# A change to a kernel

A Trainium2 kernel in raw Bass. Each change is traced through the code before it is run; then its result is given, and at the end why.

## The inputs

From the reference program:

~~~python
kernel_name = 'mk_gnn_resnorm_d1_gnn_r8_3a8f78'
_drawn_inputs = setup_inputs
def setup_inputs(seed: int=0):
    np.random.seed(seed)
    _w = jnp.asarray
    def _rec_inputs():
        import jax
        import jax.numpy as jnp
        _gk = jax.random.key(seed)
        x = -8.776e-05 + 1 * jax.random.normal(jax.random.fold_in(_gk, 1), (6250, 256), jnp.float32)
        _s = jax.random.randint(jax.random.fold_in(_gk, 2), (100000,), 0, 6250, jnp.int32)
        _d = jax.random.randint(jax.random.fold_in(_gk, 3), (100000,), 0, 6250, jnp.int32)
        _loop = jnp.arange(6250, dtype=jnp.int32)
        src = jnp.concatenate([_s, _d, _loop])
        dst = jnp.concatenate([_d, _s, _loop])
        _o = jnp.argsort(dst, stable=True)
        src = src[_o]
        dst = dst[_o]
        edge_type_16 = jax.random.randint(jax.random.fold_in(_gk, 12), (206250,), 0, 16, jnp.int32)
        edge_weight1 = jax.random.uniform(jax.random.fold_in(_gk, 13), (206250, 1), jnp.float32, 0.0, 0.999998)
        return (x, src, dst, edge_type_16, edge_weight1)
    x, src, dst, edge_type_16, edge_weight1 = _rec_inputs()
    def _L0_gnn_setup():
        import jax, jax.numpy as jnp
        import numpy as np
        N_NODES = 2500
        N_EDGES = 40000
        NUM_RELS = 16
        IN_FEAT = 256
        OUT_FEAT = 256
        key = jax.random.key(seed)
        k_h, k_w, k_n, k_s, k_d, k_r = jax.random.split(key, 6)
        h = jax.random.normal(k_h, (N_NODES, IN_FEAT), dtype=jnp.float32)
        weight = jax.random.normal(k_w, (NUM_RELS, IN_FEAT, OUT_FEAT), dtype=jnp.float32)
        norm = jax.random.uniform(k_n, (N_EDGES, 1), dtype=jnp.float32)
        src = jax.random.randint(k_s, (N_EDGES,), 0, N_NODES, dtype=jnp.int32)
        dst = jax.random.randint(k_d, (N_EDGES,), 0, N_NODES, dtype=jnp.int32)
        rel_type = jax.random.randint(k_r, (N_EDGES,), 0, NUM_RELS, dtype=jnp.int32)
        return {'h': h, 'weight': weight, 'norm': norm, 'src': src, 'dst': dst, 'rel_type': rel_type}
    _L0_gnn_all = _L0_gnn_setup()
    _L0_gnn_in = {k: v for k, v in _L0_gnn_all.items() if k in ('weight',)}
    del _L0_gnn_all
    return {'x': x, 'src': src, 'dst': dst, 'edge_type_16': edge_type_16, 'edge_weight1': edge_weight1, 'L0_gnn_weight': _L0_gnn_in['weight']}
def setup_inputs(seed=0):
    import zlib
    import numpy as np
    out = dict(_drawn_inputs(seed))
    spreads = {}
    factors = {}
    for name, (base, spread) in spreads.items():
        noise = np.random.default_rng([zlib.crc32(name.encode()), seed]).standard_normal(out[name].shape)
        drawn = base * np.exp(spread * noise) if base else spread * noise
        out[name] = jnp.asarray(drawn.astype(out[name].dtype))
    for name, factor in factors.items():
        out[name] = (out[name] * factor).astype(out[name].dtype)
    return out
~~~

## The kernel

This version passes the check below. Parts that the changes do not touch are left out, as marked.

~~~python
from collections import namedtuple
from contextlib import ExitStack
from itertools import count
from math import ceil, sqrt
import concourse.bass as bass
from concourse import mybir
ALU = mybir.AluOpType
ACT = mybir.ActivationFunctionType
AX_X = mybir.AxisListType.X
F32 = mybir.dt.float32
F32R = mybir.dt.float32r
I32 = mybir.dt.int32
P = 128
EPS = 1e-5
SB = 128
UNIT = 1
SPREAD = 3.9
def windows(nodes, edges):
    degree = edges / nodes
    sigma = sqrt(degree)
    tiles = ceil((degree * SB + SPREAD * sigma * sqrt(SB)) / P)
    spans = []
    for b in range(0, SB, UNIT):
        first = degree * b - SPREAD * sigma * sqrt(b)
        last = degree * (b + UNIT) + SPREAD * sigma * sqrt(b + UNIT)
        spans.append((max(0, int(first // P)), min(tiles - 1, int(last // P))))
    found = []
# ... lines 28 to 31 left out
def part_windows(degree, nodes, tiles):
    sigma = sqrt(degree)
    found = []
    for j in range(tiles):
        hit = [b for b in range(nodes)
               if max(0, degree * b - SPREAD * sigma * sqrt(b)) // P <= j
               <= min(tiles - 1, (degree * (b + 1) + SPREAD * sigma * sqrt(b + 1) + P - 1) // P)]
        if hit:
            found.append((hit[0], hit[-1] + 1))
    return found
Step = namedtuple("Step", "row column first end parts")
def build(nc, x, src, dst, rel, norm, weight, out):
    N, F = x.shape
    E = src.shape[0]
    R = weight.shape[0]
    KH = F // P
    NB = ceil(N / SB)
    LAST = N - (NB - 1) * SB
    WIN = windows(N, E)
    CT = len(WIN)
    CE = CT * P
    GN = 512 // R
    GROUPS = SB // GN
    OPEN = 2
    RING = 11
    PARTS = ceil(N / GN)
    PT = 10
    BT = GROUPS * PT
    PART_EDGES = PT * P
    SHARED = 6
    DEGREE = E / N
    WMAX = max(end - first for first, end in WIN) * R
    FIRST_ENDS = (4, 9, 13, 17, 22, 26, 30, 34)
    SROW = 330
    SROWS = E // SROW
    SP = 125
    SC = SROWS // SP
    PACK = 125
    BOUNDS = PARTS - GROUPS
    HALF = BOUNDS // 2
    FIRST_AT, TOTAL_AT = 16, 212
    PAD_DST = 1 << 19
    assert FIRST_ENDS[-1] == CT - 1 <= BT - 1 and GROUPS % OPEN == 0 and PARTS == GROUPS * NB
    assert SROWS * SROW == E and SP * SC == SROWS and 2 * HALF == BOUNDS <= 192 and E % PACK == 0
    plan = [[Step(t, t, first, end, [(g, max(first, g * GN), min(end, (g + 1) * GN)) for g in range(GROUPS)
                                     if first < (g + 1) * GN and end > g * GN])
             for t, (first, end) in enumerate(WIN)]]
    for b in range(1, NB):
        steps = []
        for s in range(GROUPS):
            part, base = GROUPS * b + s, GN * s
            if part > GROUPS:
                steps.append(Step(PT * s, BT + s, base - SHARED, base, [(part - 1, base - SHARED, base)]))
            for j, (first, end) in enumerate(part_windows(DEGREE, min(GN, N - GN * part), PT)):
                steps.append(Step(PT * s + j, PT * s + j, base + first, base + end,
                                  [(part, base + first, base + end)]))
        plan.append(steps)
    LAST_TILES = len([1 for step in plan[NB - 1] if step.row >= BT - PT and step.column < BT])
    length = [len(steps) for steps in plan] + [BT, BT]
    start_of = [sum(length[:b]) for b in range(NB + 3)]
    flat = [(b, step) for b in range(NB) for step in plan[b]]
    opens, closes, row_done = {}, {}, {}
    for n, (b, step) in enumerate(flat):
        row_done[b, step.row] = n
        for part, _, _ in step.parts:
            opens.setdefault(part, n)
            closes[part] = n
    ends = [n for n, (b, step) in enumerate(flat)
            if (step.row in FIRST_ENDS if b == 0 else step.column >= BT or step.row % PT == 4) or n == len(flat) - 1]
    ends_before = [sum(1 for end in ends if end < n) for n in range(len(flat))]
    EVAC_LAG = 4
    HELPED = [b for b in range(4, NB - 1) if b % 3 == 1]
    HELPED_ROW = BT - PT + 6
    AT_ONCE = 8
    FETCH = (8, 40, 16, 40, 24)
    SLOTS = 3
    CONVERT, TURN, COPY, KEYS = range(4)
    FIRST_PREPARE = (14, 15, 16, 17)
    SECOND_PREPARE = (1, 2, 4, 6)
    PREPARE = (18, 21, 26, 31)
    AHEAD = 2
    SEEK_ROW, SEEK_GATHER, SEEK_EDGE, SEEK_TURN, SEEK_TABLE, SEEK_COUNTS, SEEK_COPY = 2, 8, 10, 9, 11, 12, 13
    WEIGHTS_AT = {12 + n * 23 // R: n for n in range(R)}
    WEIGHTS_BEFORE = 2
    SURE = 8
    CONFIRM = 3
    PRODUCT_FROM = 6
    NORM_AT = 10
    ENDED_AT, TOTAL_STEP, FLAG_AT = 12, 14, 18
    def products_at(b, t):
        if b == NB - 1:
            return 2 if PRODUCT_FROM <= t < PRODUCT_FROM + KH * R // 2 else 0
        def upto(t):
            return 0 if t < PRODUCT_FROM else ceil(KH * R * (t - PRODUCT_FROM + 1) / (length[b] - PRODUCT_FROM))
        return upto(t) - upto(t - 1)
    DIRECT = 4
    ET = 125
    NT = E // ET
    NR = 125
    NN = N // NR
    assert NT * ET == E and NN * NR == N and KH * P == F and ET <= P
    acc = nc.dram_tensor("acc", [N, F], F32, kind="Internal").ap()
    packed = nc.dram_tensor("packed", [4, E + PART_EDGES], I32, kind="Internal").ap()
    norm_i = norm.rearrange("e a -> (e a)").bitcast(I32)
    with ExitStack() as ctx:
        def sb(name, shape, dt=F32):
            return ctx.enter_context(nc.sbuf_tensor(name, shape, dt))
        fast = ExitStack()
        def sbf(name, shape, dt=F32):
            return fast.enter_context(nc.sbuf_tensor(name, shape, dt))
        def sem(name):
            return ctx.enter_context(nc.semaphore(name))
# ... lines 144 to 148 left out
        bound_col = sb("bound_col", [P, 2])
        sample_i = sb("sample_i", [P, SC], I32)
        sample = sb("sample", [P, SC])
        below = sb("below", [P, SC, BOUNDS])
        hit_row = sb("hit_row", [P, 2])
        hit_row_i = sb("hit_row_i", [P, 2], I32)
        hit_cnt = sb("hit_cnt", [P, 2])
        first_edge = sb("first_edge", [P, 2])
        first_i = sb("first_i", [1, BOUNDS], I32)
        tiles_row = sb("tiles_row", [1, BOUNDS])
        tiles_i = sb("tiles_i", [1, BOUNDS], I32)
        tiles_of = sb("tiles_of", [P, BOUNDS])
        ones_row = sb("ones_row", [1, P])
        pad_i = sb("pad_i", [64, 2, PART_EDGES // 64], I32)
        raw = sb("raw", [BT, 4, P], I32)
        raw_f = sb("raw_f", [BT, 3, P])
        meta = sb("meta", [P, SLOTS, 4, BT])
        idx = sb("idx", [P, SLOTS, BT], I32)
# ... lines 167 to 170 left out
        key_hit = sb("key_hit", [P, BT + GROUPS])
        tile_no = sb("tile_no", [P, PT])
        hits = sb("hits", [P, 1])
        total = sb("total", [P, 1])
        first_base = sb("first_base", [P, CT])
        first_width = sb("first_width", [P, CT])
        win_base = sb("win_base", [P, BT + GROUPS])
        win_width = sb("win_width", [P, BT + GROUPS])
        block_base = sb("block_base", [P, NB + 1])
        col_iota = sb("col_iota", [P, WMAX])
        rows = sb("rows", [P, BT, F])
        spread = sb("spread", [P, RING, WMAX])
        xr = sb("xr", [P, F])
        direct_idx = sb("direct_idx", [P, DIRECT], I32)
        z_rows = sb("z_rows", [P, 3, F])
        z, z_own, z_out = (z_rows[:, n, :] for n in range(3))
# ... lines 187 to 190 left out
        flag_f = sb("flag_f", [1, 1])
        flag_i = sb("flag_i", [1, 1], I32)
        w_raw = sb("w_raw", [P, 2, KH, F])
        w_parts = sbf("w_parts", [P, R, KH, 2, F], F32R)
# ... lines 195 to 197 left out
        w_sb = sb("w_sb", [P, R, KH, F])
        g_src = sb("g_src", [P, 1], I32)
        g_dst = sb("g_dst", [P, 1], I32)
        g_rel = sb("g_rel", [P, 1], I32)
        g_norm = sb("g_norm", [P, 1])
        g_dstf = sb("g_dstf", [P, 1])
# ... lines 204 to 211 left out
        g_eq = sb("g_eq", [P, P])
        g_dup = sb("g_dup", [P, P])
        g_ndup = sb("g_ndup", [P, 1])
        g_to = sb("g_to", [P, 1])
        g_toi = sb("g_toi", [P, 1], I32)
        n_stat = sb("n_stat", [P, 6])
        n_mv = sb("n_mv", [P, 2])
        n_std = sb("n_std", [P, 1])
        n_rstd = sb("n_rstd", [P, 1])
        n_out = sb("n_out", [P, F])
        ps_a = ctx.enter_context(nc.psum_tensor("ps_a", [P, OPEN, KH, GN * R], F32))
        ps_m = ctx.enter_context(nc.psum_tensor("ps_m", [P, 512], F32))
        ps_i = ctx.enter_context(nc.psum_tensor("ps_i", [P, 512], F32))
        ps_z = ctx.enter_context(nc.psum_tensor("ps_z", [P, 2, 512], F32))
        spare = rows[:, CT:BT, :].rearrange("p t f -> p (t f)")
        hit_dst = spare[:, 0:2 * SROW].bitcast(I32).rearrange("p (q e) -> p q e", q=2)
        bound_row, first_tile, first_near = (spare[:, n:n + BOUNDS]
                                             for n in range(2 * SROW, 2 * SROW + 3 * BOUNDS, BOUNDS))
        near_rows = below[:, 0:2, :].rearrange("p c b -> p (c b)")[:, 0:F]
        near_src = below[0:1, 2, 0:P].bitcast(I32)
        hit_cmp = z_rows.rearrange("p n f -> p (n f)")[:, 0:2 * SROW].rearrange("p (q e) -> p q e", q=2)
        ps_f = ps_m[:, 256:512]
        iota = ps_i[:, 0:WMAX]
        ps_t = ps_m[:, 0:KH * P].rearrange("p (k e) -> p k e", k=KH)
        ps_d = ps_z[:, 1, 0:P]
        ps_r = ps_a[:, :, 0, :]
        ps_s = ps_z[:, 0, 0:F]
        general_weights_in = sem("general_weights_in")
        constants_made = sem("constants_made")
        acc_filled = sem("acc_filled")
        general_started = sem("general_started")
        tile_edges_in = sem("tile_edges_in")
        src_rows_in = sem("src_rows_in")
        dst_rows_in = sem("dst_rows_in")
        messages_turned = sem("messages_turned")
        messages_copied = sem("messages_copied")
        relation_multiplied = sem("relation_multiplied")
        relation_added = sem("relation_added")
# ... lines 250 to 280 left out
        spreads_made = sem("spreads_made")
        tiles_summed = sem("tiles_summed")
        a_upper_made = sem("a_upper_made")
        products_made = sem("products_made")
# ... lines 285 to 290 left out
        rows_out = sem("rows_out")
        seek_steps = sem("seek_steps")
        flag_steps = sem("flag_steps")
        blocks_counted = sem("blocks_counted")
        count_ended = sem("count_ended")
        rstd_made = sem("rstd_made")
        key_steps = sem("key_steps")
        window_bases_made = sem("window_bases_made")
        window_widths_made = sem("window_widths_made")
        columns_made = sem("columns_made")
        optional_rows_in = sem("optional_rows_in")
        w_upper_made = sem("w_upper_made")
        w_lower_made = sem("w_lower_made")
        a_lower_made = sem("a_lower_made")
        rows_in = [sem(f"rows_in{n}") for n in range(GROUPS * SURE // 2)]
        late_in = [sem(f"late_in{s}") for s in range(GROUPS)]
        near_src_in = sem("near_src_in")
        near_rows_in = [sem(f"near_rows_in{n}") for n in range(2)]
        weights_in = [sem(f"weights_in{n}") for n in range(2)]
        block = ctx.enter_context(nc.Block())
        G = slice(0, ET)
        def wait(eng, s, b, per, more):
            if b * per + more > 0:
                eng.wait_ge(s, b * per + more)
        def blocks(eng, one):
            for k in range(NB + 2):
                one(k, k < NB, 1 <= k <= NB, 2 <= k)
        def signals(n):
            return ends_before[n] + 1 if n >= 0 else 0
        def prepared(b, t, step):
            if b == 0:
                return [1] if t == FIRST_PREPARE[step] else []
            found = [2] if b == 1 and t == SECOND_PREPARE[step] else []
            if t == PREPARE[step] and 3 <= b + AHEAD < NB:
                found.append(b + AHEAD)
            return found
        evacuated_at = {}
        for part, n in closes.items():
            evacuated_at.setdefault(n, []).append(part)
        def columns(b):
            return CT if b == 0 else BT
        def own_tiles(b):
            return [step.row for step in plan[b] if step.column < BT and not helped(b, step.row)]
        def helped(b, row):
            return b in HELPED and row == HELPED_ROW
        def pair(row):
            return row // PT * (SURE // 2) + row % PT // 2
        def is_late(b, row):
            return row % PT >= SURE or (b == 0 and row == CT - 1)
        upto, so_far = {}, {}
        for b in range(NB):
            for row in own_tiles(b):
                if not is_late(b, row):
                    so_far[pair(row)] = so_far.get(pair(row), 0) + 16
            for row in own_tiles(b):
                upto[b, row] = so_far.get(pair(row), 0)
        def arrives(b, row):
            return late_in[row // PT] if is_late(b, row) else rows_in[pair(row)]
        def arrival(b, row):
            if is_late(b, row):
                return late_in[row // PT], 16 if row == CT - 1 else 32
            return rows_in[pair(row)], upto[b, row]
        def fast_sync(sp):
            def load_edges(b):
                for s in range(GROUPS):
                    n = GROUPS * (b - 1) + s
                    first = sp.value_load(first_i[0:1, n:n + 1], min_val=0, max_val=E)
                    sp.dma_start(raw[PT * s:PT * s + PT, :, :],
                                 packed[:, bass.ds(first, PART_EDGES)].rearrange("a (j p) -> j a p", p=P)).then_inc(
                                     edges_in, 16)
            def open_tile(b):
                if b > HELPED[0]:
                    sp.wait_ge(tiles_summed, signals(row_done[b - 3, HELPED_ROW]))
                n = GROUPS * b - 1
                first = sp.value_load(first_i[0:1, n:n + 1], min_val=0, max_val=E)
                sp.dma_start(near_src[:, :], packed[0:1, bass.ds(first + HELPED_ROW % PT * P, P)]).then_inc(
                    near_src_in, 16)
                sp.wait_ge(near_src_in, 16 * (HELPED.index(b) + 1))
            def fetch_rows(b, chunk):
                tile = next((h for h in HELPED if h - 3 <= b < h), None)
                stage = {(-3, 1): 0, (-2, 0): 1, (-2, 1): 2, (-1, 0): 3, (-1, 1): 4}.get((b - tile, chunk)) if tile else None
                if stage is None:
                    return
                if stage == 0:
                    open_tile(tile)
                for p in range(sum(FETCH[:stage]), sum(FETCH[:stage + 1]), AT_ONCE):
                    _, found = nc.values_load_multi_w_load_instructions(
                        near_src[0:1, p:p + AT_ONCE], engines=[mybir.EngineType.SP], min_val=0, max_val=N - 1)
                    for q, row in enumerate(found):
                        sp.dma_start(near_rows[p + q:p + q + 1, :], x[bass.ds(row, 1), :]).then_inc(
                            near_rows_in[HELPED.index(tile) % 2], 16)
            def raw_left(b):
                sp.wait_ge(edges_converted, b)
                sp.wait_ge(edges_turned, b)
            def load_weights(n):
                if n >= 2:
                    sp.wait_ge(w_lower_made, n - 1)
                sp.dma_start(w_raw[:, n % 2, :, :], weight[n, :, :].rearrange("(k p) n -> p k n", p=P)).then_inc(
                    weights_in[n % 2], 16)
            sp.dma_start(direct_idx[:, :], src[0:DIRECT * P].rearrange("(j p) -> p j", p=P),
                         allow_slow_non_contiguous=True).then_inc(direct_idx_in, 16)
            for a, v in enumerate((src, dst, rel, norm_i)):
                sp.dma_start(raw[0:CT, a, :], v[0:CE].rearrange("(j p) -> j p", p=P)).then_inc(edges_in, 16)
            sp.dma_start(sample_i[0:SP, :], dst.rearrange("(p c e) -> p c e", c=SC, e=SROW)[:, :, 0],
                         allow_slow_non_contiguous=True).then_inc(samples_in, 16)
            sp.dma_start(xr[:, :], x[0:SB, :]).then_inc(own_rows_in, 16)
# ... lines 397 to 407 left out
            load_edges(3)
            for b in range(1, NB):
                if b + 3 < NB:
                    raw_left(b + 3)
                    load_edges(b + 3)
                fetch_rows(b, 0)
                sp.wait_ge(rows_normalised, b)
                rows_of = min(SB, N - b * SB)
                sp.dma_start(out[(b - 1) * SB:b * SB, :], z_out[:, :]).then_inc(rows_out, 16)
                sp.dma_start(xr[0:rows_of, :], x[b * SB:b * SB + rows_of, :]).then_inc(own_rows_in, 16)
                fetch_rows(b, 1)
            sp.wait_ge(rows_normalised, NB)
            EVEN = LAST // 16 * 16
            sp.dma_start(out[(NB - 1) * SB:N - LAST + EVEN, :], z_out[0:EVEN, :]).then_inc(rows_out, 16)
            sp.dma_start(out[N - LAST + EVEN:N, :], z_out[EVEN:LAST, :]).then_inc(rows_out, 16)
            flag = uncounted(sp)
            sp.wait_ge(rows_out, (NB + 1) * 16)
            return flag
        def fast_pool(pool):
            pool.memset(ident[:, :], 0.0).then_inc(constants_made, 1)
# ... lines 428 to 432 left out
            pool.affine_select(out=ident[:, :], in_=ident[:, :], compare_op=ALU.not_equal, fill=1.0,
                               base=0, pattern=[[-1, P]], channel_multiplier=1).then_inc(constants_made, 1)
            pool.iota(tile_no[:, :], [[1, PT]], base=0, channel_multiplier=0,
                      allow_small_or_imprecise_dtypes=True).then_inc(constants_made, 1)
            pool.memset(pad_i[:, 0, :], 0).then_inc(padding_made, 1)
# ... lines 438 to 445 left out
            def gather(b, row, arrived):
                index = direct_idx[:, row:row + 1] if b == 0 and row < DIRECT else idx[:, b % SLOTS, row:row + 1]
                pool.indirect_dma_start(rows[:, row, :], None, x,
                                        bass.IndirectOffsetOnAxis(ap=index, axis=0)).then_inc(arrived, 16)
            def confirm(s):
                pool.wait_ge(late_in[s], gathered[s])
                pool.sem_inc(optional_rows_in, 1)
            def buffers_left(b, row):
                used = [row_done[b - 1, r] for r in range(row, row + 5) if (b - 1, r) in row_done]
                if used:
                    pool.wait_ge(tiles_summed, signals(max(used)))
            def gather_first():
                pool.wait_ge(direct_idx_in, 16)
# ... lines 459 to 493 left out
        def fast_vector(dve):
            seek_step = count(1)
            key_step = count(1)
            def done(ins):
                ins.then_inc(seek_steps, 1)
                dve.wait_ge(seek_steps, next(seek_step))
            def seek_samples():
                dve.wait_ge(samples_in, 16)
                done(dve.tensor_copy(sample[0:SP, :], sample_i[0:SP, :]))
                for c in range(SC):
                    dve.tensor_scalar(below[0:SP, c, :], bound_row[0:SP, :], sample[0:SP, c:c + 1], None,
                                      ALU.is_gt).then_inc(samples_compared, 1)
            B = slice(0, HALF)
            def seek_row():
                dve.wait_ge(samples_counted, 1)
                done(dve.tensor_scalar(hit_row[B, :], ps_f[B, 0:2], -1.0, 0.0, ALU.add, ALU.max))
                dve.tensor_copy(hit_row_i[B, :], hit_row[B, :]).then_inc(hit_row_made, 1)
            def seek_edge():
                dve.wait_ge(hit_row_in, 32)
                for q in range(2):
                    done(dve.tensor_scalar(hit_cmp[B, q, :], hit_dst[B, q, :], bound_col[B, q:q + 1], None, ALU.is_lt))
                    done(dve.reduce_sum(hit_cnt[B, q:q + 1], hit_cmp[B, q, :], axis=AX_X))
                dve.scalar_tensor_tensor(out=first_edge[B, :], in0=hit_row[B, :], scalar=float(SROW),
                                         in1=hit_cnt[B, :], op0=ALU.mult, op1=ALU.add).then_inc(first_edge_made, 1)
            def seek_table():
# ... lines 519 to 522 left out
                done(dve.tensor_scalar(first_near[0:1, :], first_tile[0:1, :], float(-(1 << 23)), None, ALU.add))
                dve.tensor_scalar(first_i[0:1, :], first_near[0:1, :], float(P), None, ALU.mult).then_inc(
                    first_edges_ready, 1)
                done(dve.tensor_tensor(tiles_row[0:1, 0:BOUNDS - 1], first_near[0:1, 1:BOUNDS],
# ... lines 527 to 530 left out
            def seek_copy():
                later = sorted({step.column: step for step in plan[2]}.items())
                for column, step in later:
                    dve.memset(win_base[:, column:column + 1], float(step.first * R - 1)).then_inc(window_bases_made, 1)
                    dve.memset(win_width[:, column:column + 1], float((step.end - step.first) * R)).then_inc(
                        window_bases_made, 1)
                dve.wait_ge(window_bases_made, len(first_runs) + 3 + 2 * len(later))
                dve.wait_ge(tile_counts_spread, 1)
                dve.tensor_copy(tiles_of[:, :], ps_f[:, FIRST_AT:FIRST_AT + BOUNDS]).then_inc(tile_counts_copied, 1)
            def key_done(ins):
                ins.then_inc(key_steps, 1)
                dve.wait_ge(key_steps, next(key_step))
            def count_keys(upto, width, k):
                key_done(dve.tensor_tensor(key_in[:, 0:upto], key[:, k, 0:upto], width[:, :], ALU.is_le))
                key_done(dve.scalar_tensor_tensor(out=key_hit[:, 0:upto], in0=key[:, k, 0:upto], scalar=1.0,
                                                  in1=key_in[:, 0:upto], op0=ALU.is_ge, op1=ALU.mult))
                key_done(dve.reduce_sum(hits[:, :], key_hit[:, 0:upto], axis=AX_X))
                dve.tensor_tensor(total[:, :], total[:, :], hits[:, :], ALU.add).then_inc(blocks_counted, 1)
            def first_keys():
                dve.wait_ge(edges_copied, 1)
                m = meta[:, 0, :, 0:CT]
                dve.tensor_copy(idx[:, 0, 0:CT], m[:, 0, :]).then_inc(keys_made, 1)
                key_done(dve.scalar_tensor_tensor(out=key_a[:, 0:CT], in0=m[:, 1, :], scalar=float(R), in1=m[:, 2, :],
                                                  op0=ALU.mult, op1=ALU.add))
                key_done(dve.scalar_tensor_tensor(out=key[:, 0, 0:CT], in0=key_a[:, 0:CT], scalar=block_base[:, 0:1],
                                                  in1=first_base[:, :], op0=ALU.subtract, op1=ALU.subtract))
                count_keys(CT, first_width, 0)
# ... lines 558 to 580 left out
            def normalise(b):
# ... lines 582 to 594 left out
                dve.tensor_scalar(z_out[:, :], z[:, :], z_mv[:, 0:1], z_rstd[:, :],
                                  ALU.subtract, ALU.mult).then_inc(rows_normalised, 1)
            def lower_part(part):
                b, g = part // GROUPS, part % GROUPS
                for h in range(KH):
                    dve.wait_ge(a_upper_made, KH * part + h + 1)
                    nodes = min(GN, N - GN * part)
                    at_g = slice(g * GN, g * GN + nodes)
                    dve.tensor_tensor(a_lo[:, b % 2, h, :, at_g],
                                      ps_a[:, g % OPEN, h, 0:nodes * R].rearrange("p (n r) -> p r n", r=R),
                                      a_hi[:, b % 2, h, :, at_g].bitcast(F32), ALU.subtract).then_inc(
                                          a_lower_made, 1)
            def tile_block(b, sums, products, rows_):
                for t in range(length[b]):
                    n = start_of[b] + t
                    if b == NB - 2 and t == ENDED_AT:
                        dve.wait_ge(blocks_counted, NB)
                        dve.sem_inc(count_ended, 1)
                    if b == NB - 2 and t == FLAG_AT:
                        dve.wait_ge(flag_steps, 1)
                        dve.tensor_scalar(flag_f[:, :], ps_f[0:1, TOTAL_AT:TOTAL_AT + 1], float(E), None,
                                          ALU.not_equal).then_inc(flag_steps, 1)
                        dve.wait_ge(flag_steps, 2)
                        dve.tensor_copy(flag_i[:, :], flag_f[:, :]).then_inc(flag_steps, 1)
                    if sums:
                        if b == 0 and t in WEIGHTS_AT:
                            w = WEIGHTS_AT[t]
                            dve.wait_ge(w_upper_made, w + 1)
                            dve.tensor_tensor(w_parts[:, w, :, 1, :], w_raw[:, w % 2, :, :],
                                              w_parts[:, w, :, 0, :].bitcast(F32), ALU.subtract).then_inc(w_lower_made, 1)
                        for ahead in prepared(b, t, KEYS):
                            keys(ahead)
                        if b == 0 and t in seek:
                            seek[t]()
                        step = plan[b][t]
                        width = (step.end - step.first) * R
                        if n >= RING:
                            dve.wait_ge(tiles_summed, signals(n - RING))
                        dve.tensor_scalar(spread[:, n % RING, 0:width], iota[:, 0:width],
                                          key[:, b % SLOTS, step.column:step.column + 1],
                                          meta[:, b % SLOTS, 3, step.row:step.row + 1],
                                          ALU.is_equal, ALU.mult).then_inc(spreads_made, 1)
                    for part in evacuated_at.get(n - EVAC_LAG - 1, ()):
                        lower_part(part)
                    if rows_ and t == NORM_AT:
                        normalise(b)
            first_runs = runs([step.first * R for step in plan[0]])
            for base, t0, t1 in first_runs:
                dve.memset(first_base[:, t0:t1], float(base - 1)).then_inc(window_bases_made, 1)
            dve.memset(spare[:, 2 * SROW + BOUNDS:], 0.0).then_inc(window_bases_made, 1)
            dve.memset(total[:, :], 0.0).then_inc(window_bases_made, 1)
            dve.memset(ones_row[:, :], 1.0).then_inc(window_bases_made, 1)
            dve.memset(ones[:, :], 1.0).then_inc(columns_made, 1)
            dve.memset(eps_col[:, :], EPS).then_inc(columns_made, 1)
            dve.wait_ge(window_bases_made, len(first_runs) + 3)
            dve.wait_ge(window_widths_made, len(runs([step.end - step.first for step in plan[0]])))
            dve.wait_ge(constants_made, 6)
            dve.tensor_copy(iota, col_iota[:, :]).then_inc(columns_made, 1)
# ... lines 653 to 657 left out
        def runs(values):
            starts = [n for n, v in enumerate(values) if n == 0 or v != values[n - 1]]
            return [(values[n], n, m) for n, m in zip(starts, starts[1:] + [len(values)])]
        def fast_scalar(act):
            def convert_edges(b):
                wait(act, edges_in, b, 64, 64)
                wait(act, edges_turned, b, 1, 0)
                C = columns(b)
                act.activation(raw_f[0:C, :, :], raw[0:C, 0:3, :], ACT.Copy).then_inc(edges_converted, 1)
            def copy_edges(b):
                k, C = b % SLOTS, columns(b)
                wait(act, edges_turned, b, 1, 1)
                if b >= SLOTS:
                    act.wait_ge(spreads_made, start_of[b - SLOTS + 1])
                act.activation(meta[:, k, :, 0:C], ps_m[:, 0:4 * C].rearrange("p (a t) -> p a t", a=4),
                               ACT.Copy).then_inc(edges_copied, 1)
            def pack_edges():
                for a, v in enumerate((src, dst, rel, norm_i)):
                    act.dma_start(packed[a, 0:E].rearrange("(p e) -> p e", p=PACK),
                                  v.rearrange("(p e) -> p e", p=PACK)).then_inc(edges_packed, 16)
                act.wait_ge(padding_made, 2)
                for a in range(4):
                    act.dma_start(packed[a, E:E + PART_EDGES].rearrange("(p e) -> p e", p=64),
                                  pad_i[:, int(a == 1), :]).then_inc(edges_packed, 16)
            def evacuate(part):
                b, g = part // GROUPS, part % GROUPS
                act.wait_ge(tiles_summed, signals(closes[part]))
                if g == 0:
                    wait(act, products_made, b, 1, -1)
                nodes = min(GN, N - GN * part)
                for h in range(KH):
                    act.activation(a_hi[:, b % 2, h, :, g * GN:g * GN + nodes],
                                   ps_a[:, g % OPEN, h, 0:nodes * R].rearrange("p (n r) -> p r n", r=R),
                                   ACT.Copy).then_inc(a_upper_made, 1)
            def tile_block(b, sums, products, rows_):
                for t in range(length[b]):
                    if sums:
                        if b == 0 and t in WEIGHTS_AT:
                            n = WEIGHTS_AT[t]
                            act.wait_ge(weights_in[n % 2], 16 * (n // 2 + 1))
                            act.activation(w_parts[:, n, :, 0, :], w_raw[:, n % 2, :, :], ACT.Copy).then_inc(
                                w_upper_made, 1)
                        for ahead in prepared(b, t, CONVERT):
                            convert_edges(ahead)
                        for ahead in prepared(b, t, COPY):
                            copy_edges(ahead)
                    for part in evacuated_at.get(start_of[b] + t - EVAC_LAG, ()):
                        evacuate(part)
                    if rows_ and t == NORM_AT:
                        if b == 2:
                            act.wait_ge(columns_made, 2)
                        wait(act, variance_steps, b, 2, -2)
                        act.activation(z_std[:, :], z_mv[:, 1:2], ACT.Sqrt, bias=eps_col[:, :]).then_inc(
                            deviation_made, 1)
            convert_edges(0)
            copy_edges(0)
            pack_edges()
            blocks(act, tile_block)
        def fast_tensor(pe):
            def seek_count():
                pe.wait_ge(columns_made, 2)
                pe.wait_ge(edges_copied, 1)
                pe.wait_ge(samples_compared, SC)
                for q in range(2):
                    for c in range(SC):
                        ins = pe.matmul(ps_f[0:HALF, q:q + 1], below[0:SP, c, q * HALF:(q + 1) * HALF],
                                        ones[0:SP, :], start=c == 0, stop=c == SC - 1)
                ins.then_inc(samples_counted, 1)
            def seek_turn():
                pe.wait_ge(first_edge_made, 1)
                for q in range(2):
                    at_q = FIRST_AT + q * HALF
                    pe.transpose(ps_f[0:1, at_q:at_q + HALF], first_edge[0:HALF, q:q + 1],
                                 ident[0:HALF, 0:HALF]).then_inc(first_edge_turned, 1)
            def seek_counts():
                pe.wait_ge(tile_counts_made, 1)
                pe.matmul(ps_f[:, FIRST_AT:FIRST_AT + BOUNDS], ones_row[0:1, :], tiles_row[0:1, :],
                          start=True, stop=True).then_inc(tile_counts_spread, 1)
            def turn_edges(b):
                wait(pe, edges_converted, b, 1, 1)
                wait(pe, edges_copied, b, 1, 0)
                if b == 1:
                    pe.wait_ge(tile_counts_copied, 1)
                C = columns(b)
                for a in range(4):
                    v = raw_f[0:C, a, :] if a < 3 else raw[0:C, a, :].bitcast(F32)
                    ins = pe.transpose(ps_m[:, a * C:(a + 1) * C], v, ident[0:C, 0:C])
                ins.then_inc(edges_turned, 1)
# ... lines 746 to 759 left out
            def tile_block(b, sums, products, rows_):
                done, arrived = 0, set()
                for t in range(length[b]):
                    if sums:
                        n, step = start_of[b] + t, plan[b][t]
                        if b == NB - 2 and t == TOTAL_STEP:
                            pe.wait_ge(count_ended, 1)
                            pe.matmul(ps_f[0:1, TOTAL_AT:TOTAL_AT + 1], total[:, :], ones[:, :], start=True,
                                      stop=True).then_inc(flag_steps, 1)
                        for ahead in prepared(b, t, TURN):
                            turn_edges(ahead)
                        if b == 0 and t == SEEK_TURN:
                            seek_turn()
                        if b == 0 and t == SEEK_COUNTS:
                            seek_counts()
                        pe.wait_ge(spreads_made, n + 1)
                        if step.row not in arrived:
                            arrived.add(step.row)
                            if helped(b, step.row):
                                h = HELPED.index(b)
                                pe.wait_ge(near_rows_in[h % 2], 16 * P * (h // 2 + 1))
                            elif b == 0 or step.row % PT < SURE:
                                if arrival(b, step.row) not in arrived:
                                    arrived.add(arrival(b, step.row))
                                    pe.wait_ge(*arrival(b, step.row))
                            elif step.row % PT == SURE:
                                pe.wait_ge(optional_rows_in, GROUPS * (b - 1) + step.row // PT + 1)
                        for h in range(KH):
                            for part, begin, stop in step.parts:
                                if opens[part] == n and part >= OPEN:
                                    pe.wait_ge(a_lower_made, KH * (part - OPEN) + h + 1)
                            for part, begin, stop in step.parts:
                                g, zero = part % GROUPS, (part % GROUPS) * GN
                                if begin < 0:
                                    zero -= SB
                                ins = pe.matmul(
                                    ps_a[:, g % OPEN, h, (begin - zero) * R:(stop - zero) * R],
                                    (near_rows if helped(b, step.row) else rows[:, step.row, :])[:, h * P:(h + 1) * P],
                                    spread[:, n % RING, (begin - step.first) * R:(stop - step.first) * R],
                                    start=opens[part] == n, stop=False, skip_group_check=True)
                        if n in ends:
                            ins.then_inc(tiles_summed, 1)
                    if products:
                        for _ in range(products_at(b, t)):
                            product(b, done)
                            done += 1
            pe.wait_ge(constants_made, 4)
            turn_edges(0)
            seek_count()
            blocks(pe, tile_block)
        def uncounted(eng):
            eng.wait_ge(flag_steps, 3)
            return eng.value_load(flag_i[0:1, 0:1], min_val=0, max_val=1)
        def general_sync(sp):
            sp.dma_start(acc, x).then_inc(acc_filled, 16)
            sp.dma_start(w_sb[:, :, :, :], weight.rearrange("r (k p) n -> p r k n", p=P)).then_inc(
                general_weights_in, 16)
            sp.wait_ge(general_started, 1)
            sp.wait_ge(acc_filled, 16)
            with sp.Fori(0, NT) as i:
                sp.wait_ge(tile_ended, i + 1)
                sp.sem_inc(ticks, 1)
                at = bass.ds(i * ET, ET)
                sp.dma_start(g_src[G, :], src[at].rearrange("(p a) -> p a", a=1)).then_inc(tile_edges_in, 16)
                sp.dma_start(g_dst[G, :], dst[at].rearrange("(p a) -> p a", a=1)).then_inc(tile_edges_in, 16)
                sp.dma_start(g_rel[G, :], rel[at].rearrange("(p a) -> p a", a=1)).then_inc(tile_edges_in, 16)
                sp.dma_start(g_norm[G, :], norm[at, :]).then_inc(tile_edges_in, 16)
            sp.wait_ge(tile_ended, NT + 1)
            with sp.Fori(0, NN) as t:
                sp.dma_start(g_rows[0:NR, :], acc[bass.ds(t * NR, NR), :]).then_inc(norm_rows_in, 16)
                sp.wait_ge(norm_rows_made, t + 1)
                sp.sem_inc(ticks, 1)
                sp.dma_start(out[bass.ds(t * NR, NR), :], n_out[0:NR, :]).then_inc(norm_rows_stored, 16)
                sp.wait_ge(norm_rows_stored, t * 16 + 16)
                sp.sem_inc(ticks, 1)
        def general_pool(pool):
# ... lines 836 to 844 left out
            last_row = pool.to_reg(N - 1)
            with pool.Fori(0, NT) as i:
                pool.wait_ge(tile_edges_in, i * 64 + 64)
                pool.sem_inc(ticks, 1)
                pool.indirect_dma_start(g_rows[G, :], None, x, bass.IndirectOffsetOnAxis(ap=g_src[G, :], axis=0),
                                        bounds_check=last_row, oob_is_err=False).then_inc(src_rows_in, 16)
                pool.indirect_dma_start(g_cur[G, :], None, acc, bass.IndirectOffsetOnAxis(ap=g_dst[G, :], axis=0),
                                        bounds_check=last_row, oob_is_err=False).then_inc(dst_rows_in, 16)
                pool.wait_ge(rows_updated, i + 1)
# ... lines 854 to 858 left out
        def general_vector(dve):
# ... lines 860 to 862 left out
                def done(ins):
                    ins.then_inc(general_steps, 1)
# ... lines 865 to 897 left out
            L = slice(0, NR)
            with dve.Fori(0, NN) as t:
# ... lines 900 to 913 left out
                dve.sem_inc(norm_rows_made, 1)
        def general_scalar(act):
            with act.Fori(0, NT) as i:
                act.wait_ge(messages_turned, i * 3 + 2)
                act.activation(g_msgT[:, :, 0:ET], ps_t[:, :, 0:ET], ACT.Copy).then_inc(messages_copied, 1)
            with act.Fori(0, NN) as t:
                act.wait_ge(norm_variance_made, t + 1)
                act.activation(n_std[0:NR, :], n_mv[0:NR, 1:2], ACT.Sqrt, bias=eps_col[0:NR, :]).then_inc(
                    norm_deviation_made, 1)
        def general_tensor(pe):
# ... lines 924 to 941 left out
        def _(sp):
            flag = fast_sync(sp)
            with sp.If(flag == 1):
                general_sync(sp)
        @block.gpsimd
        def _(pool):
            fast_pool(pool)
            with pool.If(uncounted(pool) == 1):
                general_pool(pool)
        @block.vector
        def _(dve):
            fast_vector(dve)
            with dve.If(uncounted(dve) == 1):
                general_vector(dve)
        @block.scalar
        def _(act):
            fast_scalar(act)
            with act.If(uncounted(act) == 1):
                general_scalar(act)
        @block.tensor
        def _(pe):
            fast_tensor(pe)
            with pe.If(uncounted(pe) == 1):
                general_tensor(pe)
_INS = ["x", "src", "dst", "edge_type_16", "edge_weight1", "L0_gnn_weight"]
def kernel(**inputs):
# ... lines 968 to 972 left out
    for name in _INS:
        a = np.ascontiguousarray(inputs[name])
        arrays[f"in_{name}"] = a
        args.append(nc.dram_tensor(f"in_{name}", a.shape, mybir.dt.from_np(a.dtype), kind="ExternalInput").ap())
    out = nc.dram_tensor("out", inputs["x"].shape, F32, kind="ExternalOutput").ap()
# ... lines 978 to 980 left out
~~~

## The check

Each version is built for the chip and then run in the instruction-level simulator with its race detector on. The run must end, and the outputs must be finite and agree with the reference within bounds. A version can fail by a data race, a semaphore race, a deadlock, NaN or inf, wrong values, a read of memory that it has not written, or a refusal by the build. The simulator fills memory that was never written with NaN and refuses most reads of bytes that still belong to an earlier tile.

## Change 1, to the kernel above

~~~diff
--- before.py
+++ after.py
@@ -103,7 +103,10 @@
     HELPED = [b for b in range(4, NB - 1) if b % 3 == 1]
     HELPED_ROW = BT - PT + 6
     AT_ONCE = 8
-    FETCH = (8, 40, 16, 40, 24)
+    FETCH = (16, 32, 24, 32, 24)
+    EASED = [b for b in range(6, NB - 1) if b % 3 == 0]
+    EASED_ROW = BT - 2 * PT + 6
+    EASE = (12,) * 10 + (8,)
     SLOTS = 3
     CONVERT, TURN, COPY, KEYS = range(4)
     FIRST_PREPARE = (14, 15, 16, 17)
@@ -227,8 +230,10 @@
         hit_dst = spare[:, 0:2 * SROW].bitcast(I32).rearrange("p (q e) -> p q e", q=2)
         bound_row, first_tile, first_near = (spare[:, n:n + BOUNDS]
                                              for n in range(2 * SROW, 2 * SROW + 3 * BOUNDS, BOUNDS))
-        near_rows = below[:, 0:2, :].rearrange("p c b -> p (c b)")[:, 0:F]
-        near_src = below[0:1, 2, 0:P].bitcast(I32)
+        spare = below[:, :, :].rearrange("p c b -> p (c b)")
+        near_rows, near_src = spare[:, 0:F], spare[0:1, 2 * F:2 * F + P].bitcast(I32)
+        NODE = "an edge's source is a node's number, as the row gathers take it too"
+        ease_rows, ease_src = spare[:, F:2 * F], spare[0:1, 2 * F + P:2 * F + 2 * P].bitcast(I32)
         hit_cmp = z_rows.rearrange("p n f -> p (n f)")[:, 0:2 * SROW].rearrange("p (q e) -> p q e", q=2)
         ps_f = ps_m[:, 256:512]
         iota = ps_i[:, 0:WMAX]
@@ -306,6 +311,8 @@
         late_in = [sem(f"late_in{s}") for s in range(GROUPS)]
         near_src_in = sem("near_src_in")
         near_rows_in = [sem(f"near_rows_in{n}") for n in range(2)]
+        ease_src_in = sem("ease_src_in")
+        ease_rows_in = [sem(f"ease_rows_in{n}") for n in range(2)]
         weights_in = [sem(f"weights_in{n}") for n in range(2)]
         block = ctx.enter_context(nc.Block())
         G = slice(0, ET)
@@ -330,9 +337,11 @@
         def columns(b):
             return CT if b == 0 else BT
         def own_tiles(b):
-            return [step.row for step in plan[b] if step.column < BT and not helped(b, step.row)]
+            return [step.row for step in plan[b] if step.column < BT and not helped(b, step.row) and not eased(b, step.row)]
         def helped(b, row):
             return b in HELPED and row == HELPED_ROW
+        def eased(b, row):
+            return b in EASED and row == EASED_ROW
         def pair(row):
             return row // PT * (SURE // 2) + row % PT // 2
         def is_late(b, row):
@@ -375,7 +384,8 @@
                     open_tile(tile)
                 for p in range(sum(FETCH[:stage]), sum(FETCH[:stage + 1]), AT_ONCE):
                     _, found = nc.values_load_multi_w_load_instructions(
-                        near_src[0:1, p:p + AT_ONCE], engines=[mybir.EngineType.SP], min_val=0, max_val=N - 1)
+                        near_src[0:1, p:p + AT_ONCE], engines=[mybir.EngineType.SP], min_val=0, max_val=N - 1,
+                        skip_runtime_bounds_check_because=NODE)
                     for q, row in enumerate(found):
                         sp.dma_start(near_rows[p + q:p + q + 1, :], x[bass.ds(row, 1), :]).then_inc(
                             near_rows_in[HELPED.index(tile) % 2], 16)
@@ -689,6 +699,31 @@
                     act.activation(a_hi[:, b % 2, h, :, g * GN:g * GN + nodes],
                                    ps_a[:, g % OPEN, h, 0:nodes * R].rearrange("p (n r) -> p r n", r=R),
                                    ACT.Copy).then_inc(a_upper_made, 1)
+            def open_tile(b):
+                if b > EASED[0]:
+                    act.wait_ge(tiles_summed, signals(row_done[b - 3, EASED_ROW]))
+                n = GROUPS * b - 2
+                first = act.value_load(first_i[0:1, n:n + 1], min_val=0, max_val=E)
+                act.dma_start(ease_src[:, :], packed[0:1, bass.ds(first + EASED_ROW % PT * P, P)]).then_inc(
+                    ease_src_in, 16)
+            def fetch_rows(part):
+                b = part // GROUPS
+                tile = next((h for h in EASED if h - 3 <= b < h), None)
+                if tile is None:
+                    return
+                stage = part - GROUPS * (tile - 3)
+                if stage == 0:
+                    open_tile(tile)
+                    return
+                if stage == 1:
+                    act.wait_ge(ease_src_in, 16 * (EASED.index(tile) + 1))
+                for p in range(sum(EASE[:stage - 1]), sum(EASE[:stage]), 4):
+                    _, found = nc.values_load_multi_w_load_instructions(
+                        ease_src[0:1, p:p + 4], engines=[mybir.EngineType.Activation], min_val=0, max_val=N - 1,
+                        skip_runtime_bounds_check_because=NODE)
+                    for q, row in enumerate(found):
+                        act.dma_start(ease_rows[p + q:p + q + 1, :], x[bass.ds(row, 1), :]).then_inc(
+                            ease_rows_in[EASED.index(tile) % 2], 16)
             def tile_block(b, sums, products, rows_):
                 for t in range(length[b]):
                     if sums:
@@ -703,6 +738,7 @@
                             copy_edges(ahead)
                     for part in evacuated_at.get(start_of[b] + t - EVAC_LAG, ()):
                         evacuate(part)
+                        fetch_rows(part)
                     if rows_ and t == NORM_AT:
                         if b == 2:
                             act.wait_ge(columns_made, 2)
@@ -778,12 +814,20 @@
                             if helped(b, step.row):
                                 h = HELPED.index(b)
                                 pe.wait_ge(near_rows_in[h % 2], 16 * P * (h // 2 + 1))
+                            elif eased(b, step.row):
+                                h = EASED.index(b)
+                                pe.wait_ge(ease_rows_in[h % 2], 16 * P * (h // 2 + 1))
                             elif b == 0 or step.row % PT < SURE:
                                 if arrival(b, step.row) not in arrived:
                                     arrived.add(arrival(b, step.row))
                                     pe.wait_ge(*arrival(b, step.row))
                             elif step.row % PT == SURE:
                                 pe.wait_ge(optional_rows_in, GROUPS * (b - 1) + step.row // PT + 1)
+                        gathered = rows[:, step.row, :]
+                        if helped(b, step.row):
+                            gathered = near_rows
+                        elif eased(b, step.row):
+                            gathered = ease_rows
                         for h in range(KH):
                             for part, begin, stop in step.parts:
                                 if opens[part] == n and part >= OPEN:
@@ -794,7 +838,7 @@
                                     zero -= SB
                                 ins = pe.matmul(
                                     ps_a[:, g % OPEN, h, (begin - zero) * R:(stop - zero) * R],
-                                    (near_rows if helped(b, step.row) else rows[:, step.row, :])[:, h * P:(h + 1) * P],
+                                    gathered[:, h * P:(h + 1) * P],
                                     spread[:, n % RING, (begin - step.first) * R:(stop - step.first) * R],
                                     start=opens[part] == n, stop=False, skip_group_check=True)
                         if n in ends:
~~~

### Trace

1. The diff, in order.
   - Constants: `FETCH` is regrouped. `EASED`, `EASED_ROW` and `EASE` are new.
   - SBUF views: `near_rows`/`near_src` move inside `below`, `ease_rows`/`ease_src` are added there, and the name `spare` is rebound.
   - Semaphores: `ease_src_in` and two `ease_rows_in`.
   - `own_tiles`/`eased`: one more tile leaves the Pool gathers.
   - SP's value loads gain a skip reason.
   - ScalarE gains `open_tile` and `fetch_rows`, called after `evacuate(part)`.
   - TensorE waits on `ease_rows_in` and reads `gathered`.

2. Sizes. N=6250, E=206250, R=16, F=256, NB=49, GN=32, GROUPS=4, PT=10, BT=40, BOUNDS=192, SC=5. `FETCH` sums to 128 with entries 16, 32, 24, 32, 24, all multiples of 8. `EASE` is ten 12s plus 8 = 128, all multiples of 4. `EASED` is 6, 9, ..., 45. `EASED_ROW` = 40-20+6 = 26, so j=6 of group 2. The index `n = GROUPS * b - 2` stands for part n+GROUPS, by analogy with `n = GROUPS * (b - 1) + s`: s=2 gives 4b-2. This agrees.

3. Do the views collide? `below` has 5*192 = 960 columns. `near_rows` takes 0:256, `ease_rows` 256:512, `near_src` 512:640 and `ease_src` 640:768. They are disjoint and inside. `below`'s last reader is `seek_count`, which TensorE issues before any `tile_block`. The first ease write is in block 3, behind `tiles_summed` from later TensorE work. The views close.

4. Who else uses the name `spare`? `bound_row, first_tile, first_near` are unpacked from a generator before the rebind, so they keep the old view `rows[:, CT:BT, :]`. `fast_vector` runs later and takes the new binding: `dve.memset(spare[:, 2 * SROW + BOUNDS:], 0.0)`. Before, this zeroed columns 852:1280 of rows 35..39, which is most of row 38 and all of row 39. Now it zeroes `below` columns 852:960, which `seek_samples` overwrites later on the same engine, after the wait on `window_bases_made`.

5. Does row 39 need those zeros? Block 0 has CT=35 tiles, so it does not gather rows 35..39. In block 1, j=9 is in the plan: for the last node, (1056+127+127)//128 = 10, capped at 9, so TensorE multiplies row 39. Rows with `row % PT >= SURE` are counted through `optional_rows_in`, and `tiles_of` holds how many tiles each part needs. If row 39's gather is skipped, TensorE reads NaN fill there, and zero in `spread` times NaN is NaN. `gather_block` is left out, so whether part 7 skips its tenth tile depends on unseen code and on data. About 1056 edges plus an alignment of up to 127 often fit in nine tiles. This is a likely fault in block 1, but not a certain one.

6. Tile 6 on ScalarE. For part 12 (block 3), `tile` is 6 and `stage` is 0. `b > EASED[0]` is 6 > 6, false, so no wait on `tiles_summed`; only the `ease_src` load is issued. Stage 1 waits `ease_src_in` >= 16. Stages 1..11 are parts 13..23 and load slices 0:12 up to 120:128. `ease_rows_in[0]` reaches 16*128 = 2048, which TensorE waits for at row 26 of block 6. Part 23 closes at step 0 of block 6 and is evacuated at step 4, before row 26 is needed. The first tile closes.

7. Semaphore parity: tile 9 uses `ease_rows_in[1]` and tile 12 uses index 0 with target 4096. One tile's row loads share a semaphore, but TensorE waits for the full sum, so the warning in the Trainium skill's DMA page about partial counts is respected.

8. Tile 9 on ScalarE. For part 24, b=6. `next(h for h in EASED if h - 3 <= b < h)` rejects 6 (6<6 is false) and gives 9, with `stage` 24-24 = 0. `open_tile(9)` now runs `act.wait_ge(tiles_summed, signals(row_done[b - 3, EASED_ROW]))` with b-3 = 6. What must have happened by then, and does it need ScalarE?

9. Steps of block 6, counted within the block. Each group has one carry step plus ten tiles. Group 0 is 0..10, group 1 is 11..21, group 2 is 22..32, and group 3 starts at 33. Carry steps 0, 11, 22, 33 carry parts 23, 24, 25, 26. Row 26 is step 23+6 = 29. `ends` holds steps with `column >= BT` (0, 11, 22, 33) or `row % PT == 4` (5, 16, 27, 38). So `signals(29)` counts up to the first end at or after 29, which is step 33.

10. When does ScalarE reach this wait? `closes[24]` is step 11, and `evacuated_at.get(start_of[b] + t - EVAC_LAG, ())` finds it at t=15. ScalarE evacuates part 24, then blocks in `open_tile(9)` until TensorE signals step 33. The later `evacuate(25)` at t=26 stands behind this wait in ScalarE's program. `a_upper_made` stands at 2*25 = 50.

11. How far can VectorE go? `closes[25]` is step 22. VectorE calls `lower_part(25)` at `n - EVAC_LAG - 1` = 22, so t=27, right after issuing the spread of step 27. It first runs `dve.wait_ge(a_upper_made, KH * part + h + 1)` = 51. Only `evacuate(25)` raises the count beyond 50. VectorE stops there, and spreads for steps 28 and later are never issued.

12. How far can TensorE go? Step n needs `pe.wait_ge(spreads_made, n + 1)`. Block-local step 28 lacks its spread, so TensorE stops before step 28 at the latest. Row 26 (step 29) and the end at step 33 are never reached. Could an earlier increment meet the ScalarE wait? `tiles_summed` is incremented only at `ends`; even step 27, the last of them before step 28, is one short. The RING of 11 gives no slack, since VectorE is held by `lower_part`, not by the ring.

13. A cycle is ScalarE on TensorE step 33, TensorE on VectorE spread 28, and VectorE on ScalarE's `evacuate(25)`. No timing changes it: all three are program-order waits. SP's similar wait for helped tiles is not on this path, since SP performs no evacuation.

14. Remaining places. `gathered` is [P, F] in SBUF in every branch, a legal stationary operand. DMAs from ScalarE are allowed as HWDGE by the Trainium skill's DMA page. `own_tiles` drops row 26 for eased blocks, consistently with the pair targets in `upto`. Whether the gather loops use `own_tiles` lies in lines left out.

15. Weighing. Two faults stand. The lost zeroing of rows 38 and 39 could put NaN into block 1, earlier in time, but it rests on a skipped gather that is not printed, and on the NaN stopping the run before its end. The wait cycle in block 6 is certain from printed lines and prevents the run from ending. The forecast is a hang, with NaN from the rebound `spare` as the main alternative.

Verdict before the run: it deadlocks (chance of passing: 3 in 100).

### Result

The version read memory that it had not written, or went out of bounds.

~~~text
RuntimeError: Attempt to read data for sbuf tensor rows (id: 43) accessed memory that's partially uninitialized
~~~

## Trying a fix

Steps 4 and 5 found this: the message's tensor `rows` is what TensorE reads as `gathered`, and id 43 is only its number. The rebound `spare` is the slip, so a new name suffices. The cycle of steps 8 to 13, not reached here, is also mended.

~~~diff
--- before.py
+++ after.py
@@ -107,5 +107,5 @@
     EASED = [b for b in range(6, NB - 1) if b % 3 == 0]
     EASED_ROW = BT - 2 * PT + 6
-    EASE = (12,) * 10 + (8,)
+    EASE = (16,) * 5 + (12,) * 4
     SLOTS = 3
     CONVERT, TURN, COPY, KEYS = range(4)
@@ -231,8 +231,8 @@
         bound_row, first_tile, first_near = (spare[:, n:n + BOUNDS]
                                              for n in range(2 * SROW, 2 * SROW + 3 * BOUNDS, BOUNDS))
-        spare = below[:, :, :].rearrange("p c b -> p (c b)")
-        near_rows, near_src = spare[:, 0:F], spare[0:1, 2 * F:2 * F + P].bitcast(I32)
+        sampled = below[:, :, :].rearrange("p c b -> p (c b)")
+        near_rows, near_src = sampled[:, 0:F], sampled[0:1, 2 * F:2 * F + P].bitcast(I32)
         NODE = "an edge's source is a node's number, as the row gathers take it too"
-        ease_rows, ease_src = spare[:, F:2 * F], spare[0:1, 2 * F + P:2 * F + 2 * P].bitcast(I32)
+        ease_rows, ease_src = sampled[:, F:2 * F], sampled[0:1, 2 * F + P:2 * F + 2 * P].bitcast(I32)
         hit_cmp = z_rows.rearrange("p n f -> p (n f)")[:, 0:2 * SROW].rearrange("p (q e) -> p q e", q=2)
         ps_f = ps_m[:, 256:512]
@@ -712,7 +712,8 @@
                 if tile is None:
                     return
-                stage = part - GROUPS * (tile - 3)
+                stage = part - GROUPS * (tile - 3) - 2
                 if stage == 0:
                     open_tile(tile)
+                if stage <= 0:
                     return
                 if stage == 1:
~~~

The `memset` of `spare` again zeroes the tail of `rows`. `open_tile(9)` now follows `evacuate(26)`, which already waits for step 33, so its own wait cannot block. Nine later stages carry 5*16 + 4*12 = 128 rows, ending with part 23 for tile 6, before row 26 is read. The remaining risk is whether the gathers left out skip eased rows; `own_tiles` makes that likely. Chance of passing: 83 in 100.

The patched version passed the check.

The pass confirms that the patched lines suffice together: restoring the memset's target cures the uninitialized read. No run tested the new name without the later opening, so the block 6 cycle stays a finding from the code. The forecast's guess about unseen gathers met no contradiction, and the patched version was not run on a chip. The patch keeps the eased tiles but gives up two of the eleven load stages, so up to 16 rows, not 12, follow one evacuation.

## Why change 1 failed

The stated check refuses a matmul's read of bytes never written, whatever factor they meet. Before the change the startup zeros made a skipped gather of row 39 harmless: the bytes were written, and zero weights times finite values stay zero. A chip would read leftover bytes: finite ones vanish, NaN or inf patterns do not. For the cycle, a wait must not precede, in its engine's program, work that its own signal needs.

The trace in hindsight. Steps 4 and 5 found the rebound name, but step 5 called the consequence a NaN product. The check stops the run at that read, before its product exists. Step 1 is wrong that `near_rows` moves: it keeps columns 0:256 of `below`, and only `near_src` moves, from 384:512 to 512:640.

Step 15 then ranked the block 6 cycle first because it was "certain". It also made the other fault depend on a NaN stopping the run, which is false: the refusal of an unwritten read needs no NaN. Block 1 precedes block 6 on TensorE's queue, so one skipped tenth tile, that of part 7, is enough to decide the result; block 0 already filled rows 9, 19 and 29. Step 5's own 1056 edges plus at most 127 of alignment, against 1152 in nine tiles, made that skip likely, though the gather's lines are left out and the message names no row. The existence of the memset was a further sign that rows there may be read ungathered.

The cycle of steps 8 to 13 stands, but TensorE would stop sooner than they say, before step 21: its `turn_edges(8)` waits for ScalarE's `convert_edges(8)`, which stands behind `open_tile(9)`; the failing run did not reach it.

To carry over. When a change rebinds a name that nested functions read later, resolve every later use to the new object and ask which bytes lose their initial write. Then weigh that fault against others by how likely it is and by which one the run meets first.
